# A change to a kernel

A Trainium2 kernel in Tile for eight cores. Each change is traced through the code before it is run; then its result is given, and at the end why.

## The kernel

This version passes the check below. Parts that the changes do not touch are left out, as marked.

~~~python
from concourse import mybir, bass
from concourse.libnrt import PhysicalAddress, logical_to_physical_core_id
from concourse.kernels.custom_comms.operand import remote_transfer, DstId, get_peer_info
BF = mybir.dt.bfloat16
F32 = mybir.dt.float32
FP = mybir.dt.float16
U32 = mybir.dt.uint32
ALU = mybir.AluOpType
ACTF = mybir.ActivationFunctionType
AX = mybir.AxisListType
GROUPS = [list(range(8))]
NB = 16
NP = 8
T = 176
H = 88
E = 8
J = 24
NT = 15
ROUNDS = 4
NEMB = 5
ORDER = [16, 12, 0, 8, 13, 9, 5, 1, 14, 10, 6, 2, 15, 7, 11, 3, 4]
SKEW = 4
CAP = 1024
def input_shard_spec():
    a = ("core_a", "core_b", "hbm")
    return {"x": (a, None, None, None), "txt": (a, None, None)}
def row_tiles(g):
    k, rho = divmod(g, 2)
    return (4 * k, 4 * k + 3) if rho == 0 else (4 * k + 1, 4 * k + 2)
def kernel(tc, ins, outs):
    nc = tc.nc
    x, txt, out = ins["x"], ins["txt"], outs[0]
    W, bias, cls, pos = (ins["L0_tok_" + n] for n in ("W", "b", "cls_token", "pos_emb"))
    We1, be1, We2, be2, Wk1, bk1, Wk2, bk2 = (
        ins["L0_attn_" + n] for n in ("We1", "be1", "We2", "be2", "Wk1", "bk1", "Wk2", "bk2"))
    Wr, W1, b1, W2, b2 = (ins["L0_ffn_" + n] for n in ("Wr", "W1", "b1", "W2", "b2"))
    PSUM = bass.MemoryType.PSUM
    pid = nc.partition_id()
    mm = nc.tensor.matmul
    import contextlib
    es = contextlib.ExitStack()
    with es:
        cp = es.enter_context(tc.tile_pool(name="const", bufs=1))
        ctile = lambda name, shape, dt: cp.tile(shape, dt, name=name)
        h2 = [ctile(f"h2_{k}", [H, 4, 128], F32) for k in range(NP)]
        xn2 = [ctile(f"xn2_{k}", [H, 4, 128], FP) for k in range(NP)]
# ... lines 47 to 53 left out
        identB = ctile("identB", [128, 128], BF)
# ... lines 55 to 60 left out
        pcol = ctile("pcol", [128, 2], F32)
        nc.gpsimd.iota(pcol[:], pattern=[[H, 2]], base=0, channel_multiplier=1, allow_small_or_imprecise_dtypes=True)
        m_e = ctile("m_e", [128, E], F32)
        nc.gpsimd.memset(m_e[:], 1.0)
        nc.gpsimd.affine_select(out=m_e[:], in_=m_e[:], pattern=[[-16, E]], compare_op=ALU.is_ge, fill=0.0, base=0, channel_multiplier=1)
        nc.gpsimd.affine_select(out=m_e[:], in_=m_e[:], pattern=[[16, E]], compare_op=ALU.is_ge, fill=0.0, base=15, channel_multiplier=-1)
        m_g = ctile("m_g", [128, 16], F32)
        nc.vector.tensor_reduce(out=m_g[:], in_=identF.rearrange("p (e g) -> p g e", e=E), axis=AX.X, op=ALU.add)
        m_eb = ctile("m_eb", [128, E], BF)
        nc.vector.tensor_copy(out=m_eb[:], in_=m_e[:])
        m_gb = ctile("m_gb", [128, 16], BF)
        nc.vector.tensor_copy(out=m_gb[:], in_=m_g[:])
        iot = ctile("iot", [96, T], F32)
        nc.gpsimd.iota(iot[:], pattern=[[1, T]], base=0, channel_multiplier=0, allow_small_or_imprecise_dtypes=True)
        iob = ctile("iob", [96, T], BF)
        nc.vector.tensor_copy(out=iob[:], in_=iot[:])
        fi = ctile("fi", [128, NT], F32)
        nc.gpsimd.iota(fi[:], pattern=[[1, NT]], base=1, channel_multiplier=0, allow_small_or_imprecise_dtypes=True)
        frac = ctile("frac", [128, ROUNDS, NT], F32)
        for r in range(ROUNDS):
            nc.vector.tensor_scalar(out=frac[:, r], in0=fi[:], scalar1=float(NT + 1) ** -(r + 1), scalar2=None, op0=ALU.mult)
        ones = ctile("ones", [128, 128], BF)
        nc.vector.memset(ones[:], 1.0)
        onesF = ctile("onesF", [128, 128], F32)
        nc.vector.memset(onesF[:], 1.0)
        aux = ctile("aux", [67, NP, 128], BF)
        nc.vector.memset(aux[64:67], 1.0)
# ... lines 88 to 94 left out
        nc.gpsimd.affine_select(out=sel[64:66, :, 0:144], in_=sel[64:66, :, 0:144], pattern=[[0, 2], [-1, 144]],
                                compare_op=ALU.is_ge, fill=0.0, base=1000, channel_multiplier=-1000)
        def wload(name, shape, dt, src, q):
            t = ctile(name, shape, dt)
            q.dma_start(out=t[:], in_=src)
            return t
        fp_ = es.enter_context(tc.tile_pool(name="ffn", bufs=1))
        ftile = lambda name, shape, dt: fp_.tile(shape, dt, name=name)
# ... lines 103 to 106 left out
        b2s = ctile("b2s", [128, E], F32)
        pmm = es.enter_context(tc.tile_pool(name="pmm", bufs=7, space=PSUM))
        plg = es.enter_context(tc.tile_pool(name="plg", bufs=1, space=PSUM))
        ab = contextlib.ExitStack()
        with ab:
            wp = ab.enter_context(tc.tile_pool(name="wp", bufs=2))
            w3 = ab.enter_context(tc.tile_pool(name="w3", bufs=3))
            w5 = ab.enter_context(tc.tile_pool(name="w5", bufs=4))
            xp = ab.enter_context(tc.tile_pool(name="xp", bufs=3))
            X = {}
            def load_x(k):
                t = xp.tile([96, 2, 2288], BF, name="X")
# ... lines 119 to 132 left out
            load_x(1)
            nc.gpsimd.dma_start(out=aux[0:64], in_=txt.rearrange("(k b) t d -> (b t) k d", b=2))
            nc.gpsimd.dma_start(out=aux[64:65], in_=bias[:].unsqueeze(0).unsqueeze(0).broadcast_to([1, NP, 128]))
            nc.gpsimd.dma_start(out=aux[65:66], in_=cls[0:1].broadcast_to([1, NP, 128]))
            nc.gpsimd.dma_start(out=sel[66:67, :, 0:144],
                                in_=pos[0:1, :, 0].unsqueeze(1).broadcast_to([1, 2, 144]))
            We1s = wload("We1s", [128, 256], BF, We1[:, :], nc.scalar)
            Wk1s = wload("Wk1s", [128, 256], BF, Wk1[:, :], nc.scalar)
            We2s = wload("We2s", [128, 2, 128], BF, We2.rearrange("(p c) d -> p c d", c=2), nc.scalar)
            Wk2s = wload("Wk2s", [128, 2, 128], BF, Wk2.rearrange("(p c) d -> p c d", c=2), nc.scalar)
            bvec = ctile("bvec", [128, 6], BF)
            nc.vector.memset(bvec[:], 0.0)
            nc.gpsimd.dma_start(out=bvec[:, 0:2], in_=be1[:].rearrange("(p c) -> p c", c=2))
            nc.gpsimd.dma_start(out=bvec[:, 2:4], in_=bk1[:].rearrange("(p c) -> p c", c=2))
            nc.gpsimd.dma_start(out=bvec[0:64, 4:6], in_=bk2[:].rearrange("(c p) -> p c", c=2))
            bv = ctile("bv", [128, 6], F32)
            nc.vector.tensor_copy(out=bv[:], in_=bvec[:])
            be2s = ctile("be2s", [128, 128], BF)
            nc.vector.memset(be2s[:], 0.0)
            nc.gpsimd.dma_start(out=be2s[0:1], in_=be2[:].unsqueeze(0))
            one0 = ctile("one0", [128, H], BF)
            nc.vector.memset(one0[:], 0.0)
            nc.vector.memset(one0[0:1], 1.0)
            WkP = ctile("WkP", [128, 2, 2, 128], BF)
            nc.vector.memset(WkP[:], 0.0)
            nc.vector.tensor_copy(out=WkP[:, :, :, 0:64], in_=Wk2s.rearrange("p c (q d) -> p c q d", q=2))
            Wrs = wload("Wrs", [128, E], BF, Wr[:, :], nc.gpsimd)
            WrG = ctile("WrG", [128, 16, 128], BF)
            nc.gpsimd.memset(WrG[:], 0.0)
            WrGf = WrG.rearrange("p g m -> p (g m)")
            for e in range(E):
                n = 15 * 129 + 1
                nc.gpsimd.tensor_copy(out=WrGf[:, e * 16:e * 16 + n:129],
                                      in_=Wrs[:, e:e + 1].broadcast_to([128, 16]))
            wps = pmm.tile([96, 8, 128], BF, name="mm")
            Wv = Wsb.rearrange("d (p1 s j c) -> d s j c p1", p1=16, s=2, j=8, c=3)
# ... lines 169 to 179 left out
            LG = {}
            def rstd_of(mv):
                ln = w5.tile([H, 4], F32, name="ln")
                nc.scalar.activation(out=ln[:], in_=mv[:, :, 1], func=ACTF.Ln, bias=epsc[0:H])
                rs = w5.tile([H, 4], F32, name="rs")
                nc.scalar.activation(out=rs[:], in_=ln[:], func=ACTF.Exp, scale=-0.5)
                nm = w5.tile([H, 4], F32, name="nm")
                nc.vector.scalar_tensor_tensor(out=nm[:], in0=mv[:, :, 0], scalar=-1.0, in1=rs[:], op0=ALU.mult, op1=ALU.mult)
                return rs, nm
            def pair(k):
# ... lines 190 to 192 left out
                hT = pmm.tile([128, 2, T], F32, name="mm")
# ... lines 194 to 197 left out
                hTs = wp.tile([128, 2, 2, H], F32, name="hTs")
                nc.scalar.activation(out=hTs.rearrange("p b j t -> p b t j"), in_=hT.rearrange("p b (t j) -> p b t j", j=2), func=ACTF.Copy)
                yield
                h = pmm.tile([H, 4, 128], F32, name="mm")
                for i in range(4):
                    nc.tensor.transpose(h[:, i], hTs[:, i // 2, i % 2], identF[:])
                hb = w5.tile([H, 4, 128], F32, name="hb")
                nc.scalar.activation(out=hb[:], in_=h[:], func=ACTF.Copy)
                yield
                st = w5.tile([H, 4, 6], F32, name="st")
                mv = w5.tile([H, 4, 2], F32, name="mv")
# ... lines 209 to 215 left out
                xn = wp.tile([H, 4, 128], FP, name="xn")
# ... lines 217 to 220 left out
                xTp = pmm.tile([128, 4, H], FP, name="mm")
                for i in range(4):
                    nc.tensor.transpose(xTp[:, i], xn[:, i], identH[0:H, 0:H])
                xT = wp.tile([128, 4, H], FP, name="xT")
# ... lines 225 to 227 left out
                def mlp1(nm_, w, col):
                    hs = w3.tile([128, 2, 4, H], FP, name="hid" + nm_)
                    hid[nm_] = hs
                    for c in range(2):
                        hp = pmm.tile([128, 4, H], F32, name="mm")
                        mm(hp[:], lhsT=w[:, c::2], rhs=xT[:], start=True, stop=True)
                        if nm_ == "k" and c == 0:
                            nc.vector.tensor_scalar(out=hs[:, c], in0=hp[:], scalar1=bv[:, col + c:col + c + 1], scalar2=0.0,
                                                    op0=ALU.add, op1=ALU.max)
                        else:
                            nc.scalar.activation(out=hs[:, c], in_=hp[:], func=ACTF.Relu, bias=bv[:, col + c:col + c + 1])
                mlp1("k", Wk1s, 2)
                yield
                mlp1("e", We1s, 0)
                kq = []
                for q in range(2):
                    kp = pmm.tile([128, 4, H], F32, name="mm")
                    for c in range(2):
                        mm(kp[:], lhsT=WkP[:, c, q], rhs=hid["k"][:, c], start=(c == 0), stop=(c == 1))
                    ks = w3.tile([128, 4, H], FP, name=f"kq{q}")
                    if q == 0:
                        nc.vector.tensor_scalar(out=ks[:], in0=kp[:], scalar1=bv[:, 4 + q:5 + q], scalar2=None, op0=ALU.add)
                    else:
                        nc.scalar.activation(out=ks[:], in_=kp[:], func=ACTF.Identity, bias=bv[:, 4 + q:5 + q])
                    kq.append(ks)
                Ks, Qs = kq
                yield
                ep = pmm.tile([H, 4, 128], F32, name="mm")
                mm(ep[:], lhsT=one0[:], rhs=be2s[:].unsqueeze(1).broadcast_to([128, 4, 128]), start=True, stop=False)
                for i in range(4):
                    for c in range(2):
                        mm(ep[:, i], lhsT=hid["e"][:, c, i], rhs=We2s[:, c], start=False, stop=(i == 3 and c == 1))
                em = embs_bufs[k % NEMB]
                nc.scalar.activation(out=em[:, :, 0:128], in_=ep[:], func=ACTF.Copy)
                scs = []
                for bb in range(2):
                    sc = pmm.tile([H, 2, T], F32, name="mm")
                    scs.append(sc)
                    for jq in range(2):
                        mm(sc[:, jq], lhsT=Qs[:, 2 * bb + jq], rhs=Ks[:, 2 * bb:2 * bb + 2], start=True, stop=True)
                dgs, mxs = [], []
                for bb in range(2):
                    mx = w5.tile([H, 2], F32, name=f"mx{bb}")
# ... lines 271 to 273 left out
                for bb in range(2):
                    mx = mxs[bb]
                    dg = wp.tile([H, 2, H], BF, name=f"dg{bb}")
# ... lines 277 to 282 left out
                for bb in range(2):
                    sT = pmm.tile([H, 2, T], F32, name="mm")
# ... lines 285 to 287 left out
                    AT = wp.tile([H, 2, T], FP, name=f"AT{bb}")
# ... lines 289 to 291 left out
                for bb in range(2):
                    AT = ATs[bb]
                    ot = pmm.tile([H, 2, 129], F32, name="mm")
                    for jq in range(2):
                        for jk in range(2):
                            mm(ot[:, jq], lhsT=AT[:, jk, jq * H:(jq + 1) * H], rhs=em[:, 2 * bb + jk], start=(jk == 0), stop=(jk == 1))
                    rc = w5.tile([H, 2], F32, name=f"rc{bb}")
                    nc.vector.reciprocal(out=rc[:], in_=ot[:, :, 128])
                    for jq in range(2):
                        nc.vector.scalar_tensor_tensor(out=h2[k][:, 2 * bb + jq], in0=ot[:, jq, 0:128], scalar=rc[:, jq:jq + 1],
                                                       in1=hb[:, 2 * bb + jq], op0=ALU.mult, op1=ALU.add)
                yield
                st = w5.tile([H, 4, 6], F32, name="st2")
                mv = w5.tile([H, 4, 2], F32, name="mv2")
                for i in range(4):
                    nc.vector.bn_stats(out=st[:, i], in_=h2[k][:, i])
                for i in range(4):
                    nc.vector.bn_aggr(out=mv[:, i], in_=st[:, i])
                yield
                rs, nm = rstd_of(mv)
                yield
                for i in range(4):
                    if i < 3:
# ... lines 315 to 320 left out
                x2p = pmm.tile([128, 4, H], FP, name="mm")
                for i in range(4):
                    nc.tensor.transpose(x2p[:, i], xn2[k][:, i], identH[0:H, 0:H])
                x2T = wp.tile([128, 4, H], FP, name="x2T")
                nc.scalar.activation(out=x2T[:], in_=x2p[:], func=ACTF.Copy)
                yield
                if k % 4 == 0:
                    LG[k // 4] = plg.tile([128, T], F32, name="LG")
                if k == 4:
                    mm(LG[1][:], lhsT=identF[:], rhs=cand[0]["L"][0][:], start=True, stop=False)
                for rho in range(2):
                    g = 2 * k + rho
                    rhs = x2T[:, 0:4:3] if rho == 0 else x2T[:, 1:3]
                    mm(LG[k // 4][:], lhsT=WrG[:, g], rhs=rhs, start=(g == 0), stop=(g % 8 == 7))
            def load_ffn():
                nc.sync.dma_start(out=W1s[:], in_=W1.rearrange("e d f -> d e f"))
                nc.sync.dma_start(out=W2s[:], in_=W2.rearrange("e (p c) d -> p e c d", c=4))
                nc.sync.dma_start(out=b1b[:], in_=b1.rearrange("e (p c) -> p e c", c=4))
                nc.sync.dma_start(out=b2b[:], in_=b2[:, :])
            cand = [{}, {}]
            def cand_load(half):
                cd = cand[half]
                cd["L"] = [ftile(f"L{half}{r}", [128, T], F32) for r in range(3)]
                cd["V"] = ftile(f"V{half}", [128, J + 1], F32)
                cd["I"] = ftile(f"I{half}", [128, J], U32)
                nc.vector.tensor_copy(out=cd["L"][0][:], in_=LG[half][:])
            def cand_round(half, r):
                cd = cand[half]
                vs, cur = cd["V"][:, 8 * r:8 * r + 8], cd["L"][r]
                nc.vector.max(out=vs, in_=cur[:])
                if r + 1 < J // 8:
                    nc.vector.match_replace(out=cd["L"][r + 1][:], in_to_replace=vs, in_values=cur[:], imm_value=-3.0e38)
            def cand_index(half, r):
                cd = cand[half]
                nc.vector.max_index(out=cd["I"][:, 8 * r:8 * r + 8], in_max=cd["V"][:, 8 * r:8 * r + 8], in_values=cd["L"][r][:])
            def cand_send(half):
                cd = cand[half]
                idxb = cd["idx"] = ftile(f"idxb{half}", [128, J], BF)
                nc.vector.tensor_copy(out=idxb[:], in_=cd["I"][:])
                scratch = nc.dram_tensor(f"idx_scratch{half}", [128, J], BF)
                nc.sync.dma_start(out=scratch[:, :], in_=idxb[:])
                rep_ = cd["rep"] = ftile("idxrep", [H, E, 8 * J], BF)
                nc.sync.dma_start(out=rep_[:], in_=scratch.rearrange("(e g) j -> e (g j)", e=E)[:, half * 8 * J:(half + 1) * 8 * J]
                                  .unsqueeze(0).broadcast_to([H, E, 8 * J]))
                cd["P"] = [ftile(f"P{sx}", [H, E, 8, J], BF) for sx in range(2)]
                cd["XE"] = ftile(f"XE{half}", [128, E, 8, J], FP)
            def cand_onehot(half, sx):
                cd = cand[half]
                nc.vector.tensor_scalar(out=cd["P"][sx].rearrange("p e g j -> p (e g j)"), in0=cd["rep"].rearrange("p e n -> p (e n)"),
                                        scalar1=pcol[0:H, sx:sx + 1], scalar2=None, op0=ALU.is_equal)
            def cand_gather(half, g2):
                cd = cand[half]
                gp = pmm.tile([128, 2, E, J], F32, name="mm")
                for gg in range(2):
                    g = half * 8 + 2 * g2 + gg
                    for sx, i in enumerate(row_tiles(g)):
                        mm(gp[:, gg], lhsT=xn2[i // 4][:, i % 4], rhs=cd["P"][sx][:, :, 2 * g2 + gg], start=(sx == 0), stop=(sx == 1))
                o = cd["XE"][:, :, 2 * g2:2 * g2 + 2].rearrange("p e g j -> p g e j")
                if g2 % 2:
                    nc.scalar.activation(out=o, in_=gp[:], func=ACTF.Copy)
                else:
                    nc.vector.tensor_copy(out=o, in_=gp[:])
            icol = ftile("icol", [96, 2, 16], BF)
            Q = [ftile(f"Q{h_}", [96, 2, 8, T], BF) for h_ in range(2)]
            def index_columns(half):
                icp = pmm.tile([96, 2, 8], F32, name="mm")
                am = ftile(f"am{half}", [128, E, J], BF)
                nc.vector.tensor_tensor(out=am[:], in0=cand[half]["idx"][:].unsqueeze(1).broadcast_to([128, E, J]),
                                        in1=m_eb[:].unsqueeze(2).broadcast_to([128, E, J]), op=ALU.mult)
                for q in range(2):
                    mm(icp[:, q], lhsT=am[:, 4 * q:4 * q + 4].rearrange("p e j -> p (e j)"),
                       rhs=m_gb[:, 8 * half:8 * half + 8], start=True, stop=True)
                nc.vector.tensor_copy(out=icol[:, :, 8 * half:8 * half + 8], in_=icp[:])
            def scatter_onehot(half, q):
                nc.vector.tensor_tensor(out=Q[half][:, q], in0=iob[:].unsqueeze(1).broadcast_to([96, 8, T]),
                                        in1=icol[:, q, 8 * half:8 * half + 8].unsqueeze(2).broadcast_to([96, 8, T]), op=ALU.is_equal)
            def candidates_a():
                cand_load(0)
                for r in range(3):
                    cand_round(0, r)
                    cand_index(0, r)
                    if r < 2:
                        yield
                cand_send(0)
                yield
                index_columns(0)
                yield
                yield
                scatter_onehot(0, 0)
                yield
                yield
                scatter_onehot(0, 1)
                yield
                yield
                for sx in range(2):
                    cand_onehot(0, sx)
                    yield
                for g2 in range(4):
                    cand_gather(0, g2)
                    yield
            live = []
            tick, started = 0, 0
            EN = mybir.EngineType
            with tc.manual_schedule(engines={EN.PE, EN.Activation, EN.DVE, EN.Pool}):
                while live or started < NP:
                    if started < NP and tick % SKEW == 0:
                        live.append([pair(started), 0])
                        started += 1
                        if started == 6:
# ... lines 430 to 437 left out
        sp = es.enter_context(tc.tile_pool(name="sp", bufs=2))
        of = out.rearrange("(r b) (t two) d -> t r b (two d)", two=2, r=8)
        rp = es.enter_context(tc.tile_pool(name="rp", bufs=1))
        V = cand[1]["V"] = None
# ... lines 442 to 444 left out
        YT = [ftile(f"YT{h_}", [128, 8, E, J], BF) for h_ in range(2)]
        S = [ftile(f"S{c}", [H, 4, 256], BF) for c in range(4)]
        RV = ftile("RV", [128, J + 1], F32)
        RB = ftile("RB", [128, 3], F32)
        RET = ftile("RET", [128, 3], F32)
        hid_ = {}
        def ffn_in(half, e):
            Hs = hid_[half, e] = sp.tile([128, 4, 8 * J], BF, name="Hs")
            for c2 in range(2):
                hp = pmm.tile([128, 2, 8 * J], F32, name="mm")
                for cc_ in range(2):
                    mm(hp[:, cc_], lhsT=W1s[:, e, 2 * c2 + cc_::4], rhs=cand[half]["XE"][:, e].rearrange("p g j -> p (g j)"), start=True, stop=True)
                for cc_ in range(2):
                    c = 2 * c2 + cc_
                    nc.scalar.activation(out=Hs[:, c], in_=hp[:, cc_], func=ACTF.Gelu, bias=b1s[:, 4 * e + c:4 * e + c + 1])
        yps = {}
        def ffn_out(half, e):
            if e % 2 == 0:
                yps[half] = pmm.tile([128, 2, 8, J], F32, name="mm")
            yp = yps[half]
            for c in range(4):
                mm(yp[:, e % 2].rearrange("p g j -> p (g j)"), lhsT=W2s[:, e, c], rhs=hid_[half, e][:, c], start=(c == 0), stop=(c == 3))
            if e % 2:
                nc.vector.tensor_tensor(out=YT[half][:, :, e - 1:e + 1].rearrange("p g e j -> p e g j"), in0=yp[:],
                                        in1=b2s[:, e - 1:e + 1].unsqueeze(2).unsqueeze(3).broadcast_to([128, 2, 8, J]), op=ALU.add)
        Y = [ftile(f"Y{h_}", [96, 2, 8, 128], BF) for h_ in range(2)]
        wcol = ftile("wcol", [96, 2, 16], F32)
        def weigh(half, g4):
            tp = pmm.tile([96, 4, 2, 128], BF, name="mm")
            for gg in range(4):
                for q in range(2):
                    nc.tensor.transpose(tp[:, gg, q], YT[half][:, 4 * g4 + gg, 4 * q:4 * q + 4].rearrange("p e j -> p (e j)"), identB[:])
            g0 = 8 * half + 4 * g4
            nc.vector.tensor_tensor(out=Y[half][:, :, 4 * g4:4 * g4 + 4].rearrange("p q g d -> p g q d"), in0=tp[:],
                                    in1=wcol[:, :, g0:g0 + 4].rearrange("p q g -> p g q").unsqueeze(3).broadcast_to([96, 4, 2, 128]),
                                    op=ALU.mult)
        def scatter(k):
            half, c, kk = k // 4, k // 2, k % 2
            sc = pmm.tile([H, 4, 128], F32, name="mm")
            on_act = k in (5, 7)
            if on_act:
                mm(sc[:], lhsT=identF[0:H, 0:H], rhs=h2[k][:], start=True, stop=False)
            for rho in range(2):
                g = 2 * k + rho
                for sx, i in enumerate(row_tiles(g)):
                    for q in range(2):
                        mm(sc[:, i % 4], lhsT=Q[half][:, q, g % 8, sx * H:(sx + 1) * H], rhs=Y[half][:, q, g % 8], start=(q == 0 and not on_act), stop=(q == 1 and (not on_act or (rho == 1 and sx == 1))))
            o = S[c][:, 2 * kk:2 * kk + 2].rearrange("p b (j d) -> p (b j) d", j=2)
            if on_act:
                nc.scalar.activation(out=o, in_=sc[:], func=ACTF.Copy)
            else:
                nc.vector.tensor_tensor(out=o, in0=sc[:], in1=h2[k][:], op=ALU.add)
        def bracket():
            mmx = ftile("mmx", [128, 3], F32)
            nc.vector.tensor_copy(out=mmx[:, 0:2], in_=RV[:, 0:8:7])
            nc.vector.tensor_scalar(out=mmx[:, 2:3], in0=RV[:, 7:8], scalar1=-1.0, scalar2=None, op0=ALU.mult)
            mdg = ftile("mdg", [128, 3, 128], F32)
            nc.vector.tensor_tensor(out=mdg[:], in0=identF[:].unsqueeze(1).broadcast_to([128, 3, 128]),
                                    in1=mmx[:].unsqueeze(2).broadcast_to([128, 3, 128]), op=ALU.mult)
            mrow = plg.tile([128, 3, 128], F32, name="LG")
# ... lines 505 to 507 left out
            lo = ftile("lo", [128, 1], F32)
# ... lines 509 to 511 left out
            fst = ftile("fst", [128, ROUNDS, NT], F32)
# ... lines 513 to 515 left out
            em_ = ftile("em_", [128, 1], F32)
            nc.gpsimd.tensor_tensor(out=em_[:], in0=eul[:, 0:1], in1=xm[:], op=ALU.pow)
            return lo, fst, em_
        def search(r, lo, fst):
            cmp_ = sp.tile([128, NT, J], BF, name="cmp")
            nc.vector.scalar_tensor_tensor(out=cmp_[:], in0=RV[:, 0:J].unsqueeze(1).broadcast_to([128, NT, J]), scalar=lo[:],
                                           in1=fst[:, r].unsqueeze(2).broadcast_to([128, NT, J]), op0=ALU.subtract, op1=ALU.is_ge)
            cn = sp.tile([128, NT], BF, name="cn")
            with nc.allow_low_precision(reason="counts up to 24 are exact"):
                nc.vector.tensor_reduce(out=cn[:], in_=cmp_[:], axis=AX.X, op=ALU.add)
            cs = plg.tile([128, NT], F32, name="LG")
            mm(cs[:], lhsT=ones[:], rhs=cn[:], start=True, stop=True)
            return cs
        def narrow(r, cs, lo, fst):
            ge = sp.tile([128, NT], F32, name="ge")
            cnt = sp.tile([128, 1], F32, name="cnt")
            nc.vector.tensor_scalar(out=ge[:], in0=cs[:], scalar1=float(CAP) - 0.5, scalar2=0.0, op0=ALU.is_ge, op1=ALU.add,
                                    accum_out=cnt[:])
            nlo = sp.tile([128, 1], F32, name="nlo")
            nc.vector.scalar_tensor_tensor(out=nlo[:], in0=cnt[:], scalar=fst[:, r, 0:1], in1=lo[:], op0=ALU.mult, op1=ALU.add)
            return nlo
        with tc.manual_schedule(engines={EN.PE, EN.Activation, EN.DVE}):
            cand_load(1)
            V = cand[1]["V"]
# ... lines 540 to 544 left out
            bt = plg.tile([128, E], BF, name="LG")
# ... lines 546 to 561 left out
            ffn_in(0, 1)
            lo, fst, em_ = bracket()
            ffn_out(0, 0)
            ffn_in(0, 2)
            cs = search(0, lo, fst)
            ffn_out(0, 1)
            ffn_in(0, 3)
            lo = narrow(0, cs, lo, fst)
            se = ftile("se", [128, 1], F32)
            nc.vector.tensor_tensor(out=se[:], in0=em_[:], in1=RV[:, J:J + 1], op=ALU.mult)
            zs = plg.tile([128, 1], F32, name="LG")
            mm(zs[:], lhsT=onesF[:], rhs=se[:], start=True, stop=True)
            rz = ftile("rz", [128, 1], F32)
            ffn_out(0, 2)
            ffn_in(0, 4)
            cs = search(1, lo, fst)
            cand_onehot(1, 0)
            nc.vector.reciprocal(out=rz[:], in_=zs[:])
            ffn_out(0, 3)
            ffn_in(0, 5)
            lo = narrow(1, cs, lo, fst)
            nc.vector.tensor_tensor(out=RET[:, 0:1], in0=em_[:], in1=rz[:], op=ALU.mult)
            ffn_out(0, 4)
            ffn_in(0, 6)
            cs = search(2, lo, fst)
            cand_onehot(1, 1)
            ffn_out(0, 5)
            ffn_in(0, 7)
            lo = narrow(2, cs, lo, fst)
            for g2 in range(4):
                cand_gather(1, g2)
            ffn_out(0, 6)
            cs = search(3, lo, fst)
            ffn_out(0, 7)
            ffn_in(1, 0)
            lo = narrow(3, cs, lo, fst)
            nc.vector.tensor_copy(out=RET[:, 1:2], in_=lo[:])
            nc.vector.tensor_tensor(out=RET[:, 2:3], in0=RV[:, J - 1:J], in1=lo[:], op=ALU.is_ge)
            with tc.collective(replica_groups=GROUPS, shared_outs=[RB[:]], sems=1) as cc:
                inc = cc.remote_dma_broadcast_einops(RB[:], RET[:], remote_sem=cc.sems[0],
                                                     rearrange="R (S b) t -> S (R b) t", sizes={"b": 16})
                cc.wait_inc(cc.sems[0], inc, acquire=[RB[:]])
            Wl = ftile("Wl", [128, J], F32)
            nc.gpsimd.tensor_tensor(out=Wl[:], in0=eul[:], in1=xw[:], op=ALU.pow)
            index_columns(1)
            ffn_in(1, 1)
            ffn_out(1, 0)
            wsl = ftile("wsl", [128, J], F32)
            nc.vector.tensor_scalar(out=wsl[:], in0=V[:, 0:J], scalar1=RB[:, 1:2], scalar2=RB[:, 0:1], op0=ALU.is_ge, op1=ALU.mult)
            wv = ftile("wv", [128, J], F32)
            nc.vector.tensor_tensor(out=wv[:], in0=wsl[:], in1=Wl[:], op=ALU.mult)
            amw = ftile("amw", [128, E, J], F32)
            nc.vector.tensor_tensor(out=amw[:], in0=wv[:].unsqueeze(1).broadcast_to([128, E, J]),
                                    in1=m_e[:].unsqueeze(2).broadcast_to([128, E, J]), op=ALU.mult)
            wcp = plg.tile([96, 2, 16], F32, name="LG")
            for q in range(2):
                mm(wcp[:, q], lhsT=amw[:, 4 * q:4 * q + 4].rearrange("p e j -> p (e j)"), rhs=m_g[:], start=True, stop=True)
            nc.vector.tensor_copy(out=wcol[:], in_=wcp[:])
            weigh(0, 0)
            ffn_in(1, 2)
            ffn_out(1, 1)
            scatter(0)
            weigh(0, 1)
            scatter(1)
            ffn_in(1, 3)
            ffn_out(1, 2)
            scatter(2)
            scatter(3)
            ffn_in(1, 4)
            ffn_out(1, 3)
            ffn_in(1, 5)
            ffn_out(1, 4)
            scatter_onehot(1, 0)
            ffn_in(1, 6)
            ffn_out(1, 5)
            scatter_onehot(1, 1)
            ffn_in(1, 7)
            ffn_out(1, 6)
            ffn_out(1, 7)
            weigh(1, 0)
            weigh(1, 1)
            for k in range(4, 8):
                scatter(k)
        for c in range(4):
            R = rp.tile([H, 7, 4, 256], BF, name=f"R{c}")
            with tc.collective(replica_groups=GROUPS, shared_outs=[R[:]], sems=1, alternate_barrier_sems=True) as cc:
                for arm in tc.SwitchCoreId([EN.Pool, EN.SP], n=512):
                    me = arm.logical % 8
                    base = arm.logical - me
                    at = lambda r: PhysicalAddress.from_phys(logical_to_physical_core_id(base + r, arm.node_id_4), node_id=arm.node_id_4)
                    dst = at(0)
# ... lines 653 to 663 left out
~~~

## The check

Each version is built for the chip and then run in the instruction-level simulator with its race detector on. The run must end, and the outputs must be finite and agree with the reference within bounds. A version can fail by a data race, a semaphore race, a deadlock, NaN or inf, wrong values, a read of memory that it has not written, or a refusal by the build. The simulator fills memory that was never written with NaN and refuses most reads of bytes that still belong to an earlier tile. Tile gives a tile its slot at its first write; tiles of one tag take their slots in the order in which the code first writes them, while other ready work may be reordered; a deadlock over slots is found when the kernel is built. The race detector takes semaphore waits and drains, with what follows from them, as order. Queue order serves between TensorE's matmuls and transposes, except in the row-tile case below; on another engine it does not order a compute instruction's write after an earlier compute instruction's read, whatever the distance. It also counts as data races, when nothing orders them, two engines on one PSUM bank and 32-partition quadrant, reads included; two matmuls from different row tiles of one tiling mode into one bank and quadrant; and two Pool instructions in which different Q7 cores both read or both write the same 16 partitions, the cores being counted from each operand's start partition. A wait on an engine's compute instruction covers its earlier compute instructions. Most reads of SBUF or PSUM bytes last written under another tensor's name are refused, padding included.

## Change 1, to the kernel above

~~~diff
--- before.py
+++ after.py
@@ -17,6 +17,7 @@
 J = 24
 NT = 15
 ROUNDS = 4
+NKQ = 3
 NEMB = 5
 ORDER = [16, 12, 0, 8, 13, 9, 5, 1, 14, 10, 6, 2, 15, 7, 11, 3, 4]
 SKEW = 4
@@ -66,14 +67,6 @@
         nc.gpsimd.affine_select(out=m_e[:], in_=m_e[:], pattern=[[16, E]], compare_op=ALU.is_ge, fill=0.0, base=15, channel_multiplier=-1)
         m_g = ctile("m_g", [128, 16], F32)
         nc.vector.tensor_reduce(out=m_g[:], in_=identF.rearrange("p (e g) -> p g e", e=E), axis=AX.X, op=ALU.add)
-        m_eb = ctile("m_eb", [128, E], BF)
-        nc.vector.tensor_copy(out=m_eb[:], in_=m_e[:])
-        m_gb = ctile("m_gb", [128, 16], BF)
-        nc.vector.tensor_copy(out=m_gb[:], in_=m_g[:])
-        iot = ctile("iot", [96, T], F32)
-        nc.gpsimd.iota(iot[:], pattern=[[1, T]], base=0, channel_multiplier=0, allow_small_or_imprecise_dtypes=True)
-        iob = ctile("iob", [96, T], BF)
-        nc.vector.tensor_copy(out=iob[:], in_=iot[:])
         fi = ctile("fi", [128, NT], F32)
         nc.gpsimd.iota(fi[:], pattern=[[1, NT]], base=1, channel_multiplier=0, allow_small_or_imprecise_dtypes=True)
         frac = ctile("frac", [128, ROUNDS, NT], F32)
@@ -140,22 +133,25 @@
             Wk1s = wload("Wk1s", [128, 256], BF, Wk1[:, :], nc.scalar)
             We2s = wload("We2s", [128, 2, 128], BF, We2.rearrange("(p c) d -> p c d", c=2), nc.scalar)
             Wk2s = wload("Wk2s", [128, 2, 128], BF, Wk2.rearrange("(p c) d -> p c d", c=2), nc.scalar)
-            bvec = ctile("bvec", [128, 6], BF)
+            bvec = ctile("bvec", [128, 5], BF)
             nc.vector.memset(bvec[:], 0.0)
             nc.gpsimd.dma_start(out=bvec[:, 0:2], in_=be1[:].rearrange("(p c) -> p c", c=2))
             nc.gpsimd.dma_start(out=bvec[:, 2:4], in_=bk1[:].rearrange("(p c) -> p c", c=2))
-            nc.gpsimd.dma_start(out=bvec[0:64, 4:6], in_=bk2[:].rearrange("(c p) -> p c", c=2))
-            bv = ctile("bv", [128, 6], F32)
+            nc.gpsimd.dma_start(out=bvec[:, 4:5], in_=bk2[:].unsqueeze(1))
+            bv = ctile("bv", [128, 5], F32)
             nc.vector.tensor_copy(out=bv[:], in_=bvec[:])
-            be2s = ctile("be2s", [128, 128], BF)
-            nc.vector.memset(be2s[:], 0.0)
-            nc.gpsimd.dma_start(out=be2s[0:1], in_=be2[:].unsqueeze(0))
-            one0 = ctile("one0", [128, H], BF)
-            nc.vector.memset(one0[:], 0.0)
-            nc.vector.memset(one0[0:1], 1.0)
-            WkP = ctile("WkP", [128, 2, 2, 128], BF)
-            nc.vector.memset(WkP[:], 0.0)
-            nc.vector.tensor_copy(out=WkP[:, :, :, 0:64], in_=Wk2s.rearrange("p c (q d) -> p c q d", q=2))
+            be2b = ctile("be2b", [H, 128], BF)
+            nc.gpsimd.dma_start(out=be2b[:], in_=be2[:].unsqueeze(0).broadcast_to([H, 128]))
+            be2s = ctile("be2s", [H, 128], F32)
+            nc.vector.tensor_copy(out=be2s[:], in_=be2b[:])
+            KQ = []
+            for i in range(NKQ):
+                pr = []
+                for q in range(2):
+                    t = ctile(f"kq{i}{q}", [128, 4, H], FP)
+                    nc.gpsimd.memset(t[64:128], 0.0)
+                    pr.append(t)
+                KQ.append(pr)
             Wrs = wload("Wrs", [128, E], BF, Wr[:, :], nc.gpsimd)
             WrG = ctile("WrG", [128, 16, 128], BF)
             nc.gpsimd.memset(WrG[:], 0.0)
@@ -237,26 +233,21 @@
                         else:
                             nc.scalar.activation(out=hs[:, c], in_=hp[:], func=ACTF.Relu, bias=bv[:, col + c:col + c + 1])
                 mlp1("k", Wk1s, 2)
+                hb2 = w3.tile([H, 4, 128], F32, name="hb2")
+                nc.gpsimd.tensor_tensor(out=hb2[:], in0=hb[:], in1=be2s[:].unsqueeze(1).broadcast_to([H, 4, 128]), op=ALU.add)
                 yield
                 mlp1("e", We1s, 0)
-                kq = []
-                for q in range(2):
-                    kp = pmm.tile([128, 4, H], F32, name="mm")
+                kp = pmm.tile([128, 4, H], F32, name="mm")
+                for c in range(2):
+                    mm(kp[:], lhsT=Wk2s[:, c], rhs=hid["k"][:, c], start=(c == 0), stop=(c == 1))
+                Ks, Qs = KQ[k % NKQ]
+                nc.vector.tensor_scalar(out=Ks[0:64], in0=kp[0:64], scalar1=bv[0:64, 4:5], scalar2=None, op0=ALU.add)
+                nc.scalar.activation(out=Qs[0:64], in_=kp[64:128], func=ACTF.Identity, bias=bv[64:128, 4:5])
+                yield
+                ep = pmm.tile([H, 4, 128], F32, name="mm")
+                for i in range(4):
                     for c in range(2):
-                        mm(kp[:], lhsT=WkP[:, c, q], rhs=hid["k"][:, c], start=(c == 0), stop=(c == 1))
-                    ks = w3.tile([128, 4, H], FP, name=f"kq{q}")
-                    if q == 0:
-                        nc.vector.tensor_scalar(out=ks[:], in0=kp[:], scalar1=bv[:, 4 + q:5 + q], scalar2=None, op0=ALU.add)
-                    else:
-                        nc.scalar.activation(out=ks[:], in_=kp[:], func=ACTF.Identity, bias=bv[:, 4 + q:5 + q])
-                    kq.append(ks)
-                Ks, Qs = kq
-                yield
-                ep = pmm.tile([H, 4, 128], F32, name="mm")
-                mm(ep[:], lhsT=one0[:], rhs=be2s[:].unsqueeze(1).broadcast_to([128, 4, 128]), start=True, stop=False)
-                for i in range(4):
-                    for c in range(2):
-                        mm(ep[:, i], lhsT=hid["e"][:, c, i], rhs=We2s[:, c], start=False, stop=(i == 3 and c == 1))
+                        mm(ep[:, i], lhsT=hid["e"][:, c, i], rhs=We2s[:, c], start=(c == 0), stop=(c == 1))
                 em = embs_bufs[k % NEMB]
                 nc.scalar.activation(out=em[:, :, 0:128], in_=ep[:], func=ACTF.Copy)
                 scs = []
@@ -299,7 +290,7 @@
                     nc.vector.reciprocal(out=rc[:], in_=ot[:, :, 128])
                     for jq in range(2):
                         nc.vector.scalar_tensor_tensor(out=h2[k][:, 2 * bb + jq], in0=ot[:, jq, 0:128], scalar=rc[:, jq:jq + 1],
-                                                       in1=hb[:, 2 * bb + jq], op0=ALU.mult, op1=ALU.add)
+                                                       in1=hb2[:, 2 * bb + jq], op0=ALU.mult, op1=ALU.add)
                 yield
                 st = w5.tile([H, 4, 6], F32, name="st2")
                 mv = w5.tile([H, 4, 2], F32, name="mv2")
@@ -357,16 +348,16 @@
                 cd = cand[half]
                 idxb = cd["idx"] = ftile(f"idxb{half}", [128, J], BF)
                 nc.vector.tensor_copy(out=idxb[:], in_=cd["I"][:])
-                scratch = nc.dram_tensor(f"idx_scratch{half}", [128, J], BF)
-                nc.sync.dma_start(out=scratch[:, :], in_=idxb[:])
-                rep_ = cd["rep"] = ftile("idxrep", [H, E, 8 * J], BF)
-                nc.sync.dma_start(out=rep_[:], in_=scratch.rearrange("(e g) j -> e (g j)", e=E)[:, half * 8 * J:(half + 1) * 8 * J]
-                                  .unsqueeze(0).broadcast_to([H, E, 8 * J]))
-                cd["P"] = [ftile(f"P{sx}", [H, E, 8, J], BF) for sx in range(2)]
+                scratch = nc.dram_tensor(f"idx_scratch{half}", [16, E, J], BF)
+                nc.sync.dma_start(out=scratch.rearrange("g e j -> e g j"), in_=idxb[:])
+                rep_ = cd["rep"] = ftile("idxrep", [H, 8, E * J], BF)
+                nc.sync.dma_start(out=rep_.rearrange("p g n -> p (g n)"), in_=scratch[8 * half:8 * half + 8].rearrange("g e j -> (g e j)")
+                                  .unsqueeze(0).broadcast_to([H, 8 * E * J]))
+                cd["P"] = [ftile(f"P{sx}", [H, 8, E, J], BF) for sx in range(2)]
                 cd["XE"] = ftile(f"XE{half}", [128, E, 8, J], FP)
             def cand_onehot(half, sx):
                 cd = cand[half]
-                nc.vector.tensor_scalar(out=cd["P"][sx].rearrange("p e g j -> p (e g j)"), in0=cd["rep"].rearrange("p e n -> p (e n)"),
+                nc.vector.tensor_scalar(out=cd["P"][sx].rearrange("p g e j -> p (g e j)"), in0=cd["rep"].rearrange("p g n -> p (g n)"),
                                         scalar1=pcol[0:H, sx:sx + 1], scalar2=None, op0=ALU.is_equal)
             def cand_gather(half, g2):
                 cd = cand[half]
@@ -374,26 +365,25 @@
                 for gg in range(2):
                     g = half * 8 + 2 * g2 + gg
                     for sx, i in enumerate(row_tiles(g)):
-                        mm(gp[:, gg], lhsT=xn2[i // 4][:, i % 4], rhs=cd["P"][sx][:, :, 2 * g2 + gg], start=(sx == 0), stop=(sx == 1))
+                        mm(gp[:, gg], lhsT=xn2[i // 4][:, i % 4], rhs=cd["P"][sx][:, 2 * g2 + gg], start=(sx == 0), stop=(sx == 1))
                 o = cd["XE"][:, :, 2 * g2:2 * g2 + 2].rearrange("p e g j -> p g e j")
                 if g2 % 2:
                     nc.scalar.activation(out=o, in_=gp[:], func=ACTF.Copy)
                 else:
                     nc.vector.tensor_copy(out=o, in_=gp[:])
-            icol = ftile("icol", [96, 2, 16], BF)
-            Q = [ftile(f"Q{h_}", [96, 2, 8, T], BF) for h_ in range(2)]
-            def index_columns(half):
-                icp = pmm.tile([96, 2, 8], F32, name="mm")
-                am = ftile(f"am{half}", [128, E, J], BF)
-                nc.vector.tensor_tensor(out=am[:], in0=cand[half]["idx"][:].unsqueeze(1).broadcast_to([128, E, J]),
-                                        in1=m_eb[:].unsqueeze(2).broadcast_to([128, E, J]), op=ALU.mult)
-                for q in range(2):
-                    mm(icp[:, q], lhsT=am[:, 4 * q:4 * q + 4].rearrange("p e j -> p (e j)"),
-                       rhs=m_gb[:, 8 * half:8 * half + 8], start=True, stop=True)
-                nc.vector.tensor_copy(out=icol[:, :, 8 * half:8 * half + 8], in_=icp[:])
-            def scatter_onehot(half, q):
-                nc.vector.tensor_tensor(out=Q[half][:, q], in0=iob[:].unsqueeze(1).broadcast_to([96, 8, T]),
-                                        in1=icol[:, q, 8 * half:8 * half + 8].unsqueeze(2).broadcast_to([96, 8, T]), op=ALU.is_equal)
+            Q = [ftile(f"Q{h_}", [96, 2, 8, 2, H], BF) for h_ in range(2)]
+            def scatter_onehot(half, g2, eng):
+                qp = pmm.tile([96, 2, 2, 2, H], BF, name="mm")
+                for gg in range(2):
+                    for q in range(2):
+                        for sx in range(2):
+                            nc.tensor.transpose(qp[:, q, gg, sx], cand[half]["P"][sx][:, 2 * g2 + gg, 4 * q:4 * q + 4].rearrange("p e j -> p (e j)"),
+                                                identB[0:H, 0:H])
+                o = Q[half][:, :, 2 * g2:2 * g2 + 2]
+                if eng == "act":
+                    nc.scalar.activation(out=o, in_=qp[:], func=ACTF.Copy)
+                else:
+                    nc.vector.tensor_copy(out=o, in_=qp[:])
             def candidates_a():
                 cand_load(0)
                 for r in range(3):
@@ -402,21 +392,14 @@
                     if r < 2:
                         yield
                 cand_send(0)
-                yield
-                index_columns(0)
-                yield
-                yield
-                scatter_onehot(0, 0)
-                yield
-                yield
-                scatter_onehot(0, 1)
-                yield
-                yield
+                for _ in range(6):
+                    yield
                 for sx in range(2):
                     cand_onehot(0, sx)
                     yield
                 for g2 in range(4):
                     cand_gather(0, g2)
+                    scatter_onehot(0, g2, "act")
                     yield
             live = []
             tick, started = 0, 0
@@ -460,13 +443,13 @@
         yps = {}
         def ffn_out(half, e):
             if e % 2 == 0:
-                yps[half] = pmm.tile([128, 2, 8, J], F32, name="mm")
-            yp = yps[half]
+                yps[half, e // 2] = pmm.tile([128, 2, 8, J], F32, name="mm")
+            yp = yps[half, e // 2]
             for c in range(4):
                 mm(yp[:, e % 2].rearrange("p g j -> p (g j)"), lhsT=W2s[:, e, c], rhs=hid_[half, e][:, c], start=(c == 0), stop=(c == 3))
-            if e % 2:
-                nc.vector.tensor_tensor(out=YT[half][:, :, e - 1:e + 1].rearrange("p g e j -> p e g j"), in0=yp[:],
-                                        in1=b2s[:, e - 1:e + 1].unsqueeze(2).unsqueeze(3).broadcast_to([128, 2, 8, J]), op=ALU.add)
+        def ffn_evac(half, e2):
+            nc.vector.tensor_tensor(out=YT[half][:, :, 2 * e2:2 * e2 + 2].rearrange("p g e j -> p e g j"), in0=yps[half, e2][:],
+                                    in1=b2s[:, 2 * e2:2 * e2 + 2].unsqueeze(2).unsqueeze(3).broadcast_to([128, 2, 8, J]), op=ALU.add)
         Y = [ftile(f"Y{h_}", [96, 2, 8, 128], BF) for h_ in range(2)]
         wcol = ftile("wcol", [96, 2, 16], F32)
         def weigh(half, g4):
@@ -488,7 +471,7 @@
                 g = 2 * k + rho
                 for sx, i in enumerate(row_tiles(g)):
                     for q in range(2):
-                        mm(sc[:, i % 4], lhsT=Q[half][:, q, g % 8, sx * H:(sx + 1) * H], rhs=Y[half][:, q, g % 8], start=(q == 0 and not on_act), stop=(q == 1 and (not on_act or (rho == 1 and sx == 1))))
+                        mm(sc[:, i % 4], lhsT=Q[half][:, q, g % 8, sx], rhs=Y[half][:, q, g % 8], start=(q == 0 and not on_act), stop=(q == 1 and (not on_act or (rho == 1 and sx == 1))))
             o = S[c][:, 2 * kk:2 * kk + 2].rearrange("p b (j d) -> p (b j) d", j=2)
             if on_act:
                 nc.scalar.activation(out=o, in_=sc[:], func=ACTF.Copy)
@@ -570,30 +553,24 @@
             se = ftile("se", [128, 1], F32)
             nc.vector.tensor_tensor(out=se[:], in0=em_[:], in1=RV[:, J:J + 1], op=ALU.mult)
             zs = plg.tile([128, 1], F32, name="LG")
-            mm(zs[:], lhsT=onesF[:], rhs=se[:], start=True, stop=True)
-            rz = ftile("rz", [128, 1], F32)
+            cs = search(1, lo, fst)
+            ffn_evac(0, 0)
             ffn_out(0, 2)
             ffn_in(0, 4)
-            cs = search(1, lo, fst)
+            mm(zs[:], lhsT=onesF[:], rhs=se[:], start=True, stop=True)
+            lo = narrow(1, cs, lo, fst)
+            cs = search(2, lo, fst)
             cand_onehot(1, 0)
-            nc.vector.reciprocal(out=rz[:], in_=zs[:])
             ffn_out(0, 3)
             ffn_in(0, 5)
-            lo = narrow(1, cs, lo, fst)
-            nc.vector.tensor_tensor(out=RET[:, 0:1], in0=em_[:], in1=rz[:], op=ALU.mult)
             ffn_out(0, 4)
             ffn_in(0, 6)
-            cs = search(2, lo, fst)
+            lo = narrow(2, cs, lo, fst)
+            cs = search(3, lo, fst)
             cand_onehot(1, 1)
-            ffn_out(0, 5)
-            ffn_in(0, 7)
-            lo = narrow(2, cs, lo, fst)
-            for g2 in range(4):
-                cand_gather(1, g2)
-            ffn_out(0, 6)
-            cs = search(3, lo, fst)
-            ffn_out(0, 7)
-            ffn_in(1, 0)
+            rz = ftile("rz", [128, 1], F32)
+            nc.vector.reciprocal(out=rz[:], in_=zs[:])
+            nc.vector.tensor_tensor(out=RET[:, 0:1], in0=em_[:], in1=rz[:], op=ALU.mult)
             lo = narrow(3, cs, lo, fst)
             nc.vector.tensor_copy(out=RET[:, 1:2], in_=lo[:])
             nc.vector.tensor_tensor(out=RET[:, 2:3], in0=RV[:, J - 1:J], in1=lo[:], op=ALU.is_ge)
@@ -601,11 +578,14 @@
                 inc = cc.remote_dma_broadcast_einops(RB[:], RET[:], remote_sem=cc.sems[0],
                                                      rearrange="R (S b) t -> S (R b) t", sizes={"b": 16})
                 cc.wait_inc(cc.sems[0], inc, acquire=[RB[:]])
+            ffn_evac(0, 1)
+            for g2 in range(4):
+                cand_gather(1, g2)
+            ffn_out(0, 5)
+            ffn_in(0, 7)
+            ffn_evac(0, 2)
             Wl = ftile("Wl", [128, J], F32)
             nc.gpsimd.tensor_tensor(out=Wl[:], in0=eul[:], in1=xw[:], op=ALU.pow)
-            index_columns(1)
-            ffn_in(1, 1)
-            ffn_out(1, 0)
             wsl = ftile("wsl", [128, J], F32)
             nc.vector.tensor_scalar(out=wsl[:], in0=V[:, 0:J], scalar1=RB[:, 1:2], scalar2=RB[:, 0:1], op0=ALU.is_ge, op1=ALU.mult)
             wv = ftile("wv", [128, J], F32)
@@ -613,31 +593,43 @@
             amw = ftile("amw", [128, E, J], F32)
             nc.vector.tensor_tensor(out=amw[:], in0=wv[:].unsqueeze(1).broadcast_to([128, E, J]),
                                     in1=m_e[:].unsqueeze(2).broadcast_to([128, E, J]), op=ALU.mult)
+            ffn_out(0, 6)
+            ffn_in(1, 0)
             wcp = plg.tile([96, 2, 16], F32, name="LG")
             for q in range(2):
                 mm(wcp[:, q], lhsT=amw[:, 4 * q:4 * q + 4].rearrange("p e j -> p (e j)"), rhs=m_g[:], start=True, stop=True)
             nc.vector.tensor_copy(out=wcol[:], in_=wcp[:])
+            ffn_out(0, 7)
+            ffn_in(1, 1)
+            ffn_evac(0, 3)
             weigh(0, 0)
+            ffn_out(1, 0)
             ffn_in(1, 2)
+            scatter(0)
+            scatter(1)
+            weigh(0, 1)
             ffn_out(1, 1)
-            scatter(0)
-            weigh(0, 1)
-            scatter(1)
             ffn_in(1, 3)
-            ffn_out(1, 2)
             scatter(2)
             scatter(3)
+            ffn_evac(1, 0)
+            scatter_onehot(1, 0, "dve")
+            ffn_out(1, 2)
             ffn_in(1, 4)
+            scatter_onehot(1, 1, "dve")
             ffn_out(1, 3)
             ffn_in(1, 5)
+            ffn_evac(1, 1)
+            scatter_onehot(1, 2, "dve")
             ffn_out(1, 4)
-            scatter_onehot(1, 0)
             ffn_in(1, 6)
+            scatter_onehot(1, 3, "dve")
             ffn_out(1, 5)
-            scatter_onehot(1, 1)
             ffn_in(1, 7)
+            ffn_evac(1, 2)
             ffn_out(1, 6)
             ffn_out(1, 7)
+            ffn_evac(1, 3)
             weigh(1, 0)
             weigh(1, 1)
             for k in range(4, 8):
~~~

### Trace

1. Hunks in order.
- `NKQ = 3` added.
- `m_eb`, `m_gb`, `iot`, `iob` removed.
- `bvec`/`bv` shrink to [128,5]; `bk2` loads as one 128-partition column; `be2b`/`be2s` become [88,128]; `one0`, `WkP` removed; six const tiles `kq{i}{q}` [128,4,88] FP, partitions 64:128 zeroed on Pool.
- `pair`: new `hb2` (pool w3, Pool add); one `kp` (tag "mm") replaces two; `Ks`, `Qs` come from `KQ[k % 3]`; `ep` loses its bias seed and each `i` starts its own group.
- `h2` update reads `hb2`.
- `cand_send`, `cand_onehot`, `cand_gather`: layout (e,g,j) becomes (g,e,j).
- `index_columns` removed; `scatter_onehot` builds `Q` [96,2,8,2,88] by PE transposes into `qp` (tag "mm").
- `candidates_a`: six yields, `scatter_onehot(0, g2, "act")`.
- `ffn_out` split, `ffn_evac` new; `yps` keyed by pair.
- `scatter` indexes `Q[..., sx]`.
- Tail reordered: the write and read of `zs` (pool plg, tag "LG", bufs=1) move against `search`/`narrow`; evacuations, gathers and one-hots move.

2. K and Q. Before, `WkP[:, c, q]` held columns 64q..64q+63 of `Wk2s[:, c]` and zeros above; bias came from `bk2` as "(c p) -> p c", so K had `bk2[0:64]` and Q `bk2[64:128]`. Now `kp` partitions 0:64 are K and 64:128 are Q, with `bv[p, 4] = bk2[p]`. The values match. `kp` is 4·88·4 = 1408 bytes, inside one bank. DVE reads `kp[0:64]` (quadrants 0,1), ACT reads `kp[64:128]` (quadrants 2,3): different quadrants of one bank, which the Trainium skill page "PSUM — Partial Sum Buffer" reports as running clean. The score matmul reads all 128 partitions of `Ks`, `Qs`; 0:64 are written per pair, 64:128 by `nc.gpsimd.memset(t[64:128], 0.0)` under the same name. Each memset targets its own tile. Pair k = 0, 3, 6 share `KQ[0]`; it is one tile, so the rewrite follows the earlier reads through tracked dependencies. On the ACT instruction with input at partition 64 and output at partition 0, the Trainium skill does not say; that stays open.

3. `ep` and `be2`. `ep` is 4·128·4 = 2048 bytes, one bank. Group i runs c = 0 (start) then c = 1 before group i+1 starts; the next start clears bits, not data, and group i is finished. Is moving `be2` into `hb2` equal? The update is `ot[:, jq, 0:128] * rc + hb2`, with `rc` the reciprocal of `ot[:, :, 128]`. If column 128 of `em` is ones, normalised weights sum to 1 and the bias passes through unchanged. The setup of `embs_bufs` is left out. The Pool add has only SBUF operands, all starting at partition 0.

4. Index layout. `idxb` partition p = 16e + g. The store writes `scratch[g, e, j]` through the view "g e j -> e g j", 128 runs of 24 elements, each element once. The load takes g = 8·half..8·half+7: 8·8·24 = 1536 contiguous elements, broadcast to 88 partitions, equal to 8·E·J. `P[sx][:, 2*g2+gg]` is [88, 8, 24], matching `gp[:, gg]` [128, E, J]. Consistent.

5. `scatter_onehot`. Input `P[sx][:, g, 4q:4q+4]` is [88, 96], output [96, 88]. `qp` is 8·88·2 = 1408 bytes; each slice starts at a multiple of 176 bytes with 88 elements, so pairs are aligned words. `qp` order (q, gg, sx) matches `Q[half][:, :, 2*g2:2*g2+2]`. `P` entry is 1 where index = p + 88·sx, so its transpose equals the old `Q[..., sx*H:(sx+1)*H]`. Half 0 one-hots are read before `cand_onehot(1, ·)` takes the `P` slots. For half 1, `scatter(4..7)` follow all four `scatter_onehot(1, ·)` calls.

6. Tag "LG", one slot. `plg = tc.tile_pool(name="plg", bufs=1, space=PSUM)`, and `zs`, every `cs`, `mrow`, `bt`, `wcp` are named "LG". In the passing version: `mm(zs)`, then `search(1)` whose `mm(cs)` needs the slot, then `reciprocal(out=rz, in_=zs)`, then `narrow(1)`. On DVE the reciprocal sits ahead of `narrow(1)` and needs only `mm(zs)`, so `zs` frees, `cs` is written and `narrow(1)` reads it.

New order, naming cs1..cs3 by round:
- `zs = plg.tile(...)`: no write, so no slot yet.
- `search(1)`: cs1 first written once `narrow(0)` has released cs0.
- `mm(zs[:], lhsT=onesF[:], rhs=se[:])`: `zs` is next in write order and waits for cs1's release.
- `narrow(1, cs, ...)` reads cs1; it needs `mm(cs1)` only, not `zs`. cs1 frees and `zs` takes the slot. No cycle so far.
- `search(2)`: `mm(cs2)` waits for the release of `zs`.
- `narrow(2)` reads cs2; `search(3)` needs its `nlo`; `mm(cs3)` follows cs2.
- `nc.vector.reciprocal(out=rz[:], in_=zs[:])`, the only reader of `zs`, comes after `narrow(2)`, `search(3)` and `cand_onehot(1, 1)`.

7. Does the reciprocal get ahead of `narrow(2)`? By data it needs only `mm(zs)`, so a free scheduler could hoist it. The block is `with tc.manual_schedule(engines={EN.PE, EN.Activation, EN.DVE})`, which names DVE; read as fixing code order on those queues, the DVE stream is `narrow(2)`, `search(3)`, `cand_onehot(1,1)`, reciprocal. The Trainium skill page "PSUM — Partial Sum Buffer" gives VectorE's queue as strict FIFO. The chain then reads: `narrow(2)`'s `tensor_scalar(in0=cs[:])` waits for `mm(cs2)`; `mm(cs2)` waits for the single "LG" slot; the slot is held by `zs` until the reciprocal; the reciprocal stands behind `narrow(2)` on DVE. No other instruction reads `zs`. That is a closed cycle, found when the kernel is built.

8. Tag "mm", seven slots, with deferred evacuation. `yps[0,0]` lives to `ffn_evac(0,0)`. `yps[0,1]` (from `ffn_out(0,2)`) lives to `ffn_evac(0,1)` after the collective; `yps[0,2]` (from `ffn_out(0,4)`) to `ffn_evac(0,2)`. Two held, five left for `hp` and `gp`, each released by the copy or Gelu directly after it. Every e = 0..7 of both halves gets `ffn_in` before `ffn_out`, and `ffn_evac(0,3)` precedes `weigh(0,0)`, `ffn_evac(1,3)` precedes `weigh(1,0)`.

9. Tag "Hs", two slots. `ffn_in(0,3)`, `ffn_out(0,2)`, `ffn_in(0,4)`, `ffn_out(0,3)`, `ffn_in(0,5)`, `ffn_out(0,4)`, `ffn_in(0,6)`, `ffn_out(0,5)`, `ffn_in(0,7)`, `ffn_out(0,6)`, `ffn_in(1,0)`, `ffn_out(0,7)`, `ffn_in(1,1)`: each new tile follows the release of the one two back. Tag "nlo" (2 slots): `narrow(r)` reads the previous tile and writes the other slot. `wcp` comes after cs3 is read by `narrow(3)`.

10. SBUF per partition: added `KQ` 6·704 = 4224 and `hb2` 3·2048 = 6144 bytes; removed `kq0`/`kq1` 2·3·704 = 4224, `WkP` 1024, `iot` 704, `iob` 352. The total cannot be formed from the printed lines.

11. Weighing. Steps 2 to 5 and 8 to 9 find shapes, layouts and groups consistent. Two points stay open: the partition-shifted activation, which could be refused earlier in tracing, and SBUF growth of a few KiB; both are only possible. The "LG" cycle of step 7 holds on every schedule that keeps DVE in code order inside the manual block, and it would be met at build time, before any simulation. The expected outcome is a deadlock over the single "LG" slot among `zs`, cs2, `narrow(2)` and the late reciprocal.

Verdict before the run: it deadlocks (chance of passing: 6 in 100).

### Result

The version deadlocked.

~~~text
concourse.bass_interp.DeadlockException: Deadlock detected!
Tile LG_1852 (needed by I-1853, InstMatmult from kernel.py::510) is waiting for a slot of tag 'LG' (without tag= or offset=, a tile's tag is its name) of pool 'plg' (bufs=1); all of that tag's slots are held by LG_1818.
If the tiles on a line above must be live at the same time, raise bufs= for their tag or give some of them another tag.
Core 0, ins I-1855, InstMatmult from kernel.py::449 deadlocked waiting for instruction I-1853, InstMatmult from kernel.py::510 to start in instruction I-1855
Core 0, ins I-1856, InstMatmult from kernel.py::449 deadlocked waiting for instruction I-1855, InstMatmult from kernel.py::449 to start in instruction I-1856
Core 0, ins I-1857, InstMatmult from kernel.py::449 deadlocked waiting for instruction I-1856, InstMatmult from kernel.py::449 to start in instruction I-1857
Core 0, ins I-1861, InstMatmult from kernel.py::439 deadlocked waiting for instruction I-1858, InstMatmult from kernel.py::449 to start in instruction I-1861
Core 0, ins I-1862, InstMatmult from kernel.py::439 deadlocked waiting for instruction I-1861, InstMatmult from kernel.py::439 to start in instruction I-1862
Core 0, ins I-1863, InstActivation from kernel.py::442 deadlocked waiting for instruction I-1861, InstMatmult from kernel.py::439 to complete in instruction I-1863
Core 0, ins I-1863, InstActivation from kernel.py::442 deadlocked waiting for instruction I-1862, InstMatmult from kernel.py::439 to complete in instruction I-1863
Core 0, ins I-1864, InstActivation from kernel.py::442 deadlocked waiting for instruction I-1863, InstActivati
~~~

## Trying a fix

Step 7 found this fault. Counted from the code, LG_1818 is `zs`, LG_1852 is cs2 and I-1853 is the matmul of `search(2)`. The repair tried here puts the only reader of `zs` ahead of `narrow(2)` on DVE; the moved matmul can stay.

~~~diff
--- before.py
+++ after.py
@@ -561,4 +561,6 @@
             lo = narrow(1, cs, lo, fst)
             cs = search(2, lo, fst)
+            rz = ftile("rz", [128, 1], F32)
+            nc.vector.reciprocal(out=rz[:], in_=zs[:])
             cand_onehot(1, 0)
             ffn_out(0, 3)
@@ -569,6 +571,4 @@
             cs = search(3, lo, fst)
             cand_onehot(1, 1)
-            rz = ftile("rz", [128, 1], F32)
-            nc.vector.reciprocal(out=rz[:], in_=zs[:])
             nc.vector.tensor_tensor(out=RET[:, 0:1], in0=em_[:], in1=rz[:], op=ALU.mult)
             lo = narrow(3, cs, lo, fst)
~~~

The reciprocal now needs only `mm(zs)`, which needs only `narrow(1)`; both stand ahead of it. `zs` then frees the slot, cs2 is written and `narrow(2)` reads it. No tile is added. Hidden faults remain possible: a race between the Pool memsets from partition 64 and full-height Pool writes, SBUF growth, or the ScalarE copy across partitions. The similar older code on Pool passed, so passing is more likely. Chance of passing: 77 in 100.

The patched version passed the check.

The run confirms that the reciprocal's place was the fault of the build, and that no second fault shows in the check; the patched version was not run on a chip. The patch cures it. It gives up the late reciprocal, and `mm(cs2)` still waits for it over the shared slot. A tile of tag "mm" for `zs` may be another repair. The forecast's "which needs only `narrow(1)`" is false: `mm(zs)` also reads `se`.

## Why change 1 failed

By the message and the code, a single slot passes on only after its holder's last reader, and inside `tc.manual_schedule` DVE keeps code order. Before the change `zs` also had tag "LG", but its reciprocal stood before `narrow(1, ...)`, the reader of the next `cs`, so the slot could always pass on.

On a chip. The build stops while the instructions are being ordered, so no program exists and nothing reaches a chip.

The trace in hindsight. Steps 6 and 7 decided it, and both hold. The byte counts 1408, 2048, 4224 and 6144 recount. Step 7 took `manual_schedule` as holding DVE in code order, an inference the deadlock bears out. Step 3 rested on the left-out `embs_bufs` setup, step 10 on unprinted sizes. Step 10's lists are also incomplete: `be2b` and the wider `be2s` are added, and `one0`, `icol`, `am0` and `am1` are among the tiles removed. Step 9 is wrong for r = 0: `narrow(0)` reads the `lo` of `bracket()`, not a tile of tag "nlo"; the slots still suffice. The patched version keeps the activation from `kp[64:128]` to `Qs[0:64]`, the `be2` move into `hb2` and the added SBUF tiles, so those doubts close for the build and the simulator.

To carry over. When instructions are reordered inside a `manual_schedule` block, list the tiles of each tag in first-write order. Check that no access of a tile depends, through data, slots or the order on its engine, on the tile that must take over its slot; with bufs=1 that is the next tile of the tag.
